# A change to a kernel

A Trainium2 kernel in raw Bass. Each change is traced through the code before it is run; then its result is given, and at the end why.

## The inputs

The reference program's inputs, by name, type and shape:

~~~text
x: float32 [6250, 256]
src: int32 [100000]
dst: int32 [100000]
L0_gnn_W_self: float32 [256, 256]
L0_gnn_W_neigh: float32 [256, 256]
L0_gnn_b: float32 [256]
L0_ffn_gamma: float32 [256]
L0_ffn_beta: float32 [256]
L0_ffn_Wr: float32 [256, 8]
L0_ffn_br: float32 [8]
L0_ffn_W1: float32 [8, 256, 512]
L0_ffn_b1: float32 [8, 512]
L0_ffn_W2: float32 [8, 512, 256]
L0_ffn_b2: float32 [8, 256]
~~~

## The kernel

This version passes the check below. Parts that the changes do not touch are left out, as marked.

~~~python
import math
from contextlib import ExitStack
import concourse.bass as bass
from concourse import mybir
P = 128
F32 = mybir.dt.float32
I32 = mybir.dt.int32
U32 = mybir.dt.uint32
ALU = mybir.AluOpType
ACT = mybir.ActivationFunctionType
AX = mybir.AxisListType
EPS = 1e-5
GT = 4
GS = 4
# ... lines 15 to 17 left out
XF = 3
XP = 6
XR = 10
XW = 3
XY = 6
CONSTS = 18
# ... lines 24 to 29 stand in the diff
TILE_GAP = 1.75
BLOCK_STEPS = {"turn": (0, 0), "copy": (1, 0), "product": (2, 1), "x1": (3, 1), "root": (3, 1), "normal": (4, 2),
# ... lines 32 to 34 left out
TILE_STEPS = {"turn": (0, 0), "copy": (1, 0), "hidden": (2, 1), "bias": (3, 1), "gelu": (3, 1), "result": (4, 2),
              "weigh": (5, 2), "add": (9, 5)}
DENSE_STEPS = {"hidden": 0, "bias": 1, "gelu": 1, "result": 2, "sum": 3}
def plan(NB, NG, NE):
    done_at = []
# ... lines 40 to 43 left out
    late = NB - 3
    block_at = {step: [] for step in BLOCK_STEPS}
# ... lines 46 to 54 left out
        for step, at in BLOCK_STEPS.items():
            block_at[step].append(first + at[n >= late])
    placed = [n + 1 - sum(d <= n for d in DENSE_BLOCKS) for n in range(NB)]
    lists = []
# ... lines 59 to 61 left out
    runs, tight, list_of = [], [], []
    at = 0.0
# ... lines 64 to 67 left out
    at = 0.0
    for c, (n, upto) in enumerate(lists):
        ready = max(block_at["scatter"][n], block_at["list"][n]) + 2
        for j in range(len(tight), upto):
# ... lines 72 to 74 left out
            at = max(at + (gap if tight[-1] else TILE_GAP), ready)
            list_of.append(c)
            runs.append((at + TILE_STEPS["hidden"][tight[-1]], True, j))
    order = []
    dense_at = {step: [] for step in DENSE_STEPS}
    tile_at = {step: [] for step in TILE_STEPS}
    slot = 0
    for at, is_tile, i in sorted(runs):
        slot = max(slot + 1, math.ceil(at))
        order.append((is_tile, i))
        if is_tile:
            for step, off in TILE_STEPS.items():
                tile_at[step].append(slot - TILE_STEPS["hidden"][tight[i]] + off[tight[i]])
        else:
# ... lines 89 to 95 stand in the diff
    NT = src.shape[1]
    NG = NT // GT
    DK = D // P
    NE, _, H = w1.shape
    HK = H // P
    R = D + 2
    NJ_ALL = (2 * NP + NE * (P - 1)) // P
    CAP = NP + P
# ... lines 104 to 120 stand in the diff
                   for i in range(UNITS - 1))
# ... lines 122 to 127 stand in the diff
    unchecked = {"skip_runtime_bounds_check_because": "worked out on the chip from node numbers, within these bounds"}
    with ExitStack() as ctx:
        def sb(name, shape, dt=F32):
            return ctx.enter_context(nc.sbuf_tensor(name, shape, dt))
        def sem(name):
            return ctx.enter_context(nc.semaphore(name))
        bank = [ctx.enter_context(nc.psum_tensor(f"bank{i}", [P, 512], F32)) for i in range(8)]
        turned_b, hidden_b, result_b, sums_b, product_b, small_b = bank[2:8]
# ... lines 136 to 139 left out
        w1_of = [heap[:, behind + s * DK * H:behind + (s + 1) * DK * H].rearrange("p (k h) -> p k h", k=DK) for s in range(XW)]
# ... lines 141 to 143 left out
        agg = sb("agg", [P, NB + 1, D + 1])
        ring = sb("ring", [P, GS * GT, D + 1])
        onehot = sb("onehot", [P, GS, GT, P])
# ... lines 147 to 157 left out
        upper = sb("upper", [P, P])
# ... lines 159 to 165 stand in the diff
        signs = sb("signs", [P, 2])
        eps_1 = sb("eps_1", [P, 1])
        eps_2 = sb("eps_2", [P, 1])
        empty_row = sb("empty_row", [P, R])
        src_sb = sb("src_sb", [P, NT], I32)
# ... lines 171 to 177 stand in the diff
        in_first = sb("in_first", [P, NG])
        base_f = in_first[0:1, :]
        in_second = sb("in_second", [P, NG])
        n_missed = sb("n_missed", [P, 2])
        missed_i = sb("missed_i", [1, 1], I32)
# ... lines 183 to 188 left out
        xf = [sb(f"xf{s}", [P, D]) for s in range(XF)]
        ff = [sb(f"ff{s}", [P, D]) for s in range(XF)]
        rows = [sb(f"rows{s}", [P, 2, R]) for s in range(XP)]
# ... lines 192 to 212 left out
        fresh = sb("fresh", [1, NE])
        upto = sb("upto", [1, NE + 1])
        handed = sb("handed", [1, NE])
# ... lines 216 to 218 left out
        list_f = sb("list_f", [1, 2, NJ_ALL])
        list_i = sb("list_i", [1, NJ_ALL, 2], I32)
# ... lines 221 to 229 stand in the diff
        y_out = [inside[:, s * D:(s + 1) * D] for s in range(in_scratch)] + [sb(f"y_out{s}", [P, D]) for s in range(in_scratch, XY)]
        small_in, dst_in, src_in, w2_in, b_in = (sem(n) for n in ("small_in", "dst_in", "src_in", "w2_in", "b_in"))
        x_in = [sem(f"x_in{c}") for c in range(LC_N)]
        consts, agg_zero, ring_ones = (sem(n) for n in ("consts", "agg_zero", "ring_ones"))
        var_ready, root_ready, stats_ready, feat_ready = (sem(n) for n in ("var_ready", "root_ready", "stats_ready", "feat_ready"))
        table_out = sem("table_out")
        trash_out = sem("trash_out")
        base_ready, base_bc, miss_sum, miss_bc, miss_ready = (
# ... lines 238 to 240 left out
        hot_ready, summed, added = (sem(n) for n in ("hot_ready", "summed", "added"))
        m_idx, m_gathered, m_hot, m_sum, m_add, edges_done = (
            sem(n) for n in ("m_idx", "m_gathered", "m_hot", "m_sum", "m_add", "edges_done"))
        gate_pe, gate_act, gate_dve, gate_pool, gate_sp = (sem(f"gate_{n}") for n in ("pe", "act", "dve", "pool", "sp"))
        class Pass:
            def __init__(self, name, planned):
                self.planned = planned
                def one(n):
                    return sem(f"{name}_{n}")
                def ring_of(n, depth):
                    return [sem(f"{name}_{n}{s}") for s in range(depth if planned else 1)]
# ... lines 252 to 274 left out
                self.hidden = one("hidden")
                self.biased = one("biased")
# ... lines 277 to 283 stand in the diff
                self.c_choose = one("c_choose")
                self.c_place = one("c_place")
# ... lines 286 to 292 stand in the diff
            def nth(self, n):
                return rank[n] if self.planned else n
            def unit(self, j):
                return unit_of_tile[j] if self.planned else j
            def slot(self, n, depth):
                return n % depth if self.planned else 0
            def use(self, n, depth):
                return n // depth + 1 if self.planned else n + 1
            def freed(self, n, depth):
                return max(n - depth + 1, 0) if self.planned else n
# ... lines 303 to 308 stand in the diff
            return t[bass.ds(b * P, P), :]
        def blocks_in(t, step, ahead=0):
            return [n for n in range(NB) if block_at[step][n] - ahead == t]
        def routed_in(t, step):
            return [n for n in blocks_in(t, step) if n < LAST and n not in DENSE_BLOCKS]
        def tiles_in(t, step, ahead=0):
# ... lines 315 to 322 stand in the diff
        @block.sync
        def _(sp):
            def hold(s, v):
                if isinstance(v, int) and v == 0:
                    return
                sp.wait_ge(s, v)
                if not isinstance(v, int):
                    sp.sem_inc(gate_sp, 1)
# ... lines 331 to 347 left out
            sp.wait_ge(consts, CONSTS)
            sp.dma_start(out[NP:NP + P, :], empty_row[:, 0:D]).then_inc(trash_out, 16)
            sp.dma_start(rows_tab[NE * CAP:NE * CAP + P, :], empty_row[:, :]).then_inc(trash_out, 16)
# ... lines 351 to 364 stand in the diff
                        sp.wait_ge(S.scattered[m % XP], 32 * (m // XP + 1))
                else:
                    sp.wait_ge(S.scattered[0], 32 * (n + 1))
            def close_lists(S, n_lists):
                sp.wait_ge(S.listed, n_lists)
                for e0 in range(0, NE, 4):
                    ends = load_values(mybir.EngineType.SP, end_i[0:1, e0:e0 + 4], NE * CAP - P, **unchecked)
                    for end in ends:
                        sp.dma_start(rows_tab[bass.ds(end, P), :], empty_row[:, :]).then_inc(S.ends_out, 16)
# ... lines 374 to 381 stand in the diff
                w = unit_of_dense[u] % XW
                hold(main.hidden, main.freed(unit_of_dense[u], XW))
                for k in range(DK):
# ... lines 385 to 391 stand in the diff
                w = S.slot(S.unit(j), XW)
                hold(S.hidden, S.freed(S.unit(j), XW))
                e, = load_values(mybir.EngineType.SP, list_i[0:1, bass.ds(j, 1), 0], NE - 1, **unchecked)
                for k in range(DK):
                    sp.dma_start(w1_of[w][:, k, :], w1[bass.ds(e, 1), k * P:(k + 1) * P, :].rearrange("o p h -> p (o h)")).then_inc(S.w1_in[w], 16)
            load_nodes(main, 0, NB - 1)
            seen = -1
            for t in range(END):
                if t in range(1, 2 * HK, 2):
                    k = t // 2
                    sp.wait_ge(summed, t)
                    sp.dma_start(w2_sb[:, k, :, :], w2[:, k * P:(k + 1) * P, :].rearrange("e p d -> p e d")).then_inc(w2_in, 16)
                if t == 2 * HK + 1:
# ... lines 405 to 412 stand in the diff
                for u in early_in(t, "hidden", 2):
                    load_early_w1(u)
                for u in early_in(t, "sum", -1):
# ... lines 416 to 447 stand in the diff
                load_w1_of(again, 0)
# ... lines 449 to 454 stand in the diff
                if isinstance(v, int) and v == 0:
                    return
                pool.wait_ge(s, v)
                if not isinstance(v, int):
                    pool.sem_inc(gate_pool, 1)
            precise = {"allow_small_or_imprecise_dtypes": True}
# ... lines 461 to 467 stand in the diff
            pool.memset(signs[:, 0:1], 0.5).then_inc(consts, 1)
            pool.memset(signs[:, 1:2], -0.5).then_inc(consts, 1)
# ... lines 470 to 476 stand in the diff
            pool.wait_ge(consts, 1)
            pool.affine_select(out=ident[:, :], in_=ones[:, :], compare_op=ALU.is_equal, fill=0.0,
                               base=0, pattern=[[-1, P]], channel_multiplier=1).then_inc(consts, 1)
            pool.affine_select(out=upper[:, :], in_=ones[:, :], compare_op=ALU.is_gt, fill=0.0,
                               base=0, pattern=[[1, P]], channel_multiplier=-1).then_inc(consts, 1)
# ... lines 482 to 485 left out
            def gather(t):
# ... lines 487 to 489 left out
                for i in range(GT):
                    k = g * GT + i
                    pool.indirect_dma_start(ring[:, q * GT + i, 0:D], None, x if t < RAW else table,
                                            bass.IndirectOffsetOnAxis(src_sb[:, k:k + 1], 0)).then_inc(gathered[q], 16)
            def scatter_rows(S, n):
                s = S.slot(S.nth(n), XP)
                hold(S.second, S.nth(n) + 1)
                hold(S.rows_set, S.nth(n) + 1)
# ... lines 498 to 514 stand in the diff
            pool.wait_ge(ring_ones, 1)
            for c in range(LC_N - 2):
                if c < RAW:
                    gather(c)
# ... lines 519 to 539 stand in the diff
                    pool.wait_ge(m_idx, t + 1)
                    pool.sem_inc(gate_pool, 1)
                    pool.indirect_dma_start(ring[:, 0, 0:D], None, table,
                                            bass.IndirectOffsetOnAxis(idx[:, 0:1], 0)).then_inc(m_gathered, 16)
# ... lines 544 to 554 stand in the diff
                if isinstance(v, int) and v == 0:
                    return
                act.wait_ge(s, v)
                if not isinstance(v, int):
                    act.sem_inc(gate_act, 1)
# ... lines 560 to 626 left out
            def copy_row(S, j):
# ... lines 628 to 631 left out
                for k in range(DK):
                    last = act.activation(row_t[s][:, k, :], turned_b[:, k * P:(k + 1) * P], ACT.Identity,
                                          bias=gb_sb[:, 1, k:k + 1], scale=gb_sb[:, 0, k:k + 1])
                last.then_inc(S.row_copied, 1)
# ... lines 636 to 639 left out
# ... lines 640 to 645 stand in the diff
# ... lines 646 to 657 left out
                for n in blocks_in(t, "root"):
# ... lines 659 to 664 stand in the diff
# ... lines 665 to 680 left out
        def _(pe):
            def hold(s, v):
                if isinstance(v, int) and v == 0:
                    return
                pe.wait_ge(s, v)
                if not isinstance(v, int):
                    pe.sem_inc(gate_pe, 1)
# ... lines 688 to 756 left out
            def count(S, c, n):
                pe.wait_ge(S.acc_set, S.nth(n) + 1)
                if c:
                    pe.wait_ge(S.listed, c)
                issued["count"] += 1
                pe.matmul(small_b[0:1, D + 32:D + 32 + NE], ones[:, 0:1], placed_so_far[:, :], start=True, stop=True).then_inc(S.counted, 1)
# ... lines 763 to 828 left out
            for t in range(END):
# ... lines 830 to 837 left out
                for j in tiles_in(t, "hidden"):
# ... lines 839 to 862 left out
                if t == 3:
                    pe.wait_ge(miss_sum, 1)
                    pe.matmul(small_b[0:1, 0:1], n_missed[:, 0:1], ones[:, 0:1], start=True, stop=True).then_inc(miss_bc, 1)
# ... lines 866 to 877 stand in the diff
# ... lines 878 to 896 left out
        def _(dve):
            def hold(s, v):
                if isinstance(v, int) and v == 0:
                    return
                dve.wait_ge(s, v)
                if not isinstance(v, int):
                    dve.sem_inc(gate_dve, 1)
            links = [0]
            def link(ins):
                links[0] += 1
                ins.then_inc(chain, 1)
                dve.wait_ge(chain, links[0])
# ... lines 909 to 956 left out
            def one_hots(t):
                g, q = NG - 1 - t, t % GS
                if t >= GS:
                    dve.wait_ge(summed, t - GS + 1)
# ... lines 961 to 964 left out
# ... lines 965 to 980 stand in the diff
# ... lines 981 to 989 left out
# ... lines 990 to 998 stand in the diff
                    f, g = NB - 1 - n, NG - 1 - done_at[n]
                    last = dve.tensor_copy(claim[:, f - 1:f], block_i[:, g:g + 1])
# ... lines 1001 to 1028 left out
            def x1_sums(S, n):
                s, s2 = S.slot(n, XF), S.slot(n, 2)
                after = linker(S.c_sum, 2 * n, 2)
# ... lines 1032 to 1051 stand in the diff
                hold(S.scattered[p], 32 * (S.use(S.nth(n), XP) - 1))
                if S.planned and n - 1 in DENSE_BLOCKS:
                    hold(S.normal_turned, n)
                dve.tensor_scalar(rows[p][:, 0, 0:D], x1, nmv[s2][:, 0:1], nscale[s2][:, 0:1],
                                  ALU.subtract, ALU.mult).then_inc(S.normal, 1)
# ... lines 1057 to 1070 left out
            def slots(S, n, b):
# ... lines 1072 to 1075 left out
                after(dve.tensor_tensor(chosen_place[:, :, :], choice[s2][:, :, :],
                                        places[:, :].unsqueeze(1).broadcast_to([P, 2, NE]), ALU.mult))
# ... lines 1078 to 1084 stand in the diff
            def hand_out(S, c, first, upto_n, whole):
                k = upto_n - first
# ... lines 1087 to 1092 stand in the diff
                else:
# ... lines 1094 to 1109 left out
                after(dve.tensor_reduce(list_f[:, 1, 0:k], reach[:, 0:k, :], AX.X, ALU.add))
# ... lines 1111 to 1116 stand in the diff
                hold(S.result, S.freed(u, 2))
# ... lines 1118 to 1120 left out
                                  ALU.add).then_inc(S.biased, 1)
# ... lines 1122 to 1128 stand in the diff
                dve.tensor_scalar(y[:, :], y[:, :], row[S.slot(j, XR)][:, D:D + 1], None, ALU.mult).then_inc(S.y_set, 1)
            dense_hidden_b, dense_result_b = (hidden_b, bank[0]), (result_b, bank[1])
            def dense_shares(n, first):
# ... lines 1132 to 1137 left out
                after(dve.tensor_scalar(spread[0][:, :], choice[s][:, 0, :], two_shares[:, 0:1], None, ALU.mult))
# ... lines 1139 to 1145 stand in the diff
                                         op0=ALU.mult, op1=ALU.add).then_inc(d_sum, 1)
                dve.wait_ge(d_sum, 2 * u + 1)
                dve.wait_ge(main.result, unit_of_dense[u] + 1)
                dve.scalar_tensor_tensor(out=y, in0=result_b[:, 0:D], scalar=spread[1][:, e:e + 1], in1=y,
                                         op0=ALU.mult, op1=ALU.add).then_inc(d_sum, 1)
            def dense_bias(e):
                if e == 0:
                    dve.wait_ge(main.result, UNITS)
                if e >= 2:
                    dve.wait_ge(d_result, e - 1)
                dve.wait_ge(d_hidden, e + 1)
# ... lines 1157 to 1163 stand in the diff
                dve.wait_ge(d_sum, 2 * (EARLY + e) + 1)
                dve.wait_ge(d_result, e + 1)
                dve.scalar_tensor_tensor(out=y, in0=dense_result_b[e % 2][:, 0:D], scalar=spread[1][:, e:e + 1], in1=y,
                                         op0=ALU.mult, op1=ALU.add).then_inc(d_sum, 1)
            of_tile, window_of = {}, {}
            for t in range(END):
# ... lines 1170 to 1181 left out
                if t == 3:
# ... lines 1183 to 1189 stand in the diff
                    if u == 0:
                        dve.wait_ge(b_in, 32)
                    hidden_bias(main, unit_of_dense[u], u % NE)
                for j in tiles_in(t, "bias"):
                    dve.wait_ge(main.listed, list_of[j] + 1)
                    of_tile[j] = expert(j)
                    hidden_bias(main, main.unit(j), of_tile[j])
                for n in blocks_in(t, "list"):
# ... lines 1198 to 1203 stand in the diff
                    choose(main, n)
                for e in dense_in(t):
                    dense_bias(e)
                    if e == 0:
# ... lines 1208 to 1213 stand in the diff
                    if u % NE == 0:
# ... lines 1215 to 1218 left out
                if 1 <= t <= NG:
                    hold(main.sums_turned, len([n for n in range(LAST) if block_at["turn"][n] <= t]))
# ... lines 1221 to 1241 stand in the diff
                def finish_again(n):
# ... lines 1243 to 1255 left out
                dve.wait_ge(again.listed, 1)
# ... lines 1257 to 1262 stand in the diff
    import concourse.bacc as bacc
# ... lines 1264 to 1269 left out
        whole = np.full(e_pad, fill, a.dtype)
# ... lines 1271 to 1291 left out
~~~

## The check

Each version is built for the chip and then run in the instruction-level simulator with its race detector on. The run must end, and the outputs must be finite and agree with the reference within bounds. A version can fail by a data race, a semaphore race, a deadlock, NaN or inf, wrong values, a read of memory that it has not written, or a refusal by the build. The simulator fills memory that was never written with NaN and refuses most reads of bytes that still belong to an earlier tile.

## Change 1, to the kernel above

~~~diff
--- before.py
+++ after.py
@@ -24,6 +24,8 @@
 RAW = 4
 DENSE_BLOCKS = (0, 3, 6, 9)
 DENSE_GAP = (1.25, 2.4)
+MERGE_CLAIMS = ((32, 12), (40, 16), (46, 24))
+MERGE_BUFFERS = 5
 FIRST_LIST = 8
 LIST_STEP = 4
 FINISH_GAP = 3.45
@@ -89,7 +91,16 @@
             for step, off in DENSE_STEPS.items():
                 dense_at[step].append(slot + off)
     tile_at["add"] = [max(tile_at["add"][:j + 1]) for j in range(len(tight))]
-    return done_at, block_at, dense_at, lists, tile_at, list_of, order
+    merges = []
+    at = 0
+    for n, upto in (*MERGE_CLAIMS, (NB - 2, NB - 2)):
+        c = [n for n, _ in lists].index(n)
+        at = max(at, tile_at["add"][lists[c][1] - 1] + 4)
+        for m in range(len(merges) and merges[-1][0] + 1, upto + 1):
+            if m not in DENSE_BLOCKS:
+                merges.append((m, c, at if c < len(lists) - 1 and at < NG else None))
+                at += 2
+    return done_at, block_at, dense_at, lists, tile_at, list_of, order, merges
 def build(nc, x, src, dst, w_self, w_neigh, b_gnn, gamma, beta, w_r, b_r, w1, b1, w2, b2, out):
     NP, D = x.shape
     NB = NP // P
@@ -104,17 +115,19 @@
     first_of = [sum(CHUNKS[:c]) for c in range(len(CHUNKS) + 1)]
     LC_N = len(CHUNKS)
     assert first_of[-1] == NB and NG % GS == 0 and NJ_ALL <= P and DK == 2 and NE == 8
-    done_at, block_at, dense_at, lists, tile_at, list_of, order = plan(NB, NG, NE)
+    done_at, block_at, dense_at, lists, tile_at, list_of, order, merges = plan(NB, NG, NE)
     NJ = len(list_of)
     EARLY = NE * len(DENSE_BLOCKS)
     UNITS = EARLY + NJ
+    merge_buffer = [i % 2 if at is not None else i % MERGE_BUFFERS for i, (n, c, at) in enumerate(merges)]
+    merge_use = [merge_buffer[:i].count(merge_buffer[i]) for i in range(len(merges))]
+    STAGE_MERGES = len([at for n, c, at in merges if at is not None])
     unit_of_tile = [order.index((True, j)) for j in range(NJ)]
     unit_of_dense = [order.index((False, u)) for u in range(EARLY)]
     rank = [n - sum(d < n for d in DENSE_BLOCKS) for n in range(NB)]
     for d, n in enumerate(DENSE_BLOCKS):
         assert dense_at["sum"][NE * d] < block_at["choose"][n + 2]
         assert d < 1 or dense_at["hidden"][NE * d - 1] <= block_at["copy_normal"][n]
-        assert d < 2 or dense_at["sum"][NE * (d - 1) - 1] < block_at["x1"][n]
     for step, of_tile in (("hidden", "hidden"), ("bias", "bias"), ("gelu", "gelu"), ("result", "result"), ("sum", "weigh")):
         slots_of = [tile_at[of_tile][i] if is_tile else dense_at[step][i] for is_tile, i in order]
         assert all(slots_of[i] < slots_of[i + 1] or order[i][0] and order[i + 1][0] and slots_of[i] == slots_of[i + 1]
@@ -122,6 +135,7 @@
     DENSE = max(block_at["router"][NB - 1], tile_at["hidden"][-1] + 1)
     END = max(tile_at["add"][-1] + 1, DENSE + NE + 1)
     table = nc.dram_tensor("feature_table", [NP, D], F32, kind="Internal").ap()
+    node_rows = nc.dram_tensor("node_rows", [2 * NP + P, D], F32, kind="Internal").ap()
     rows_tab = nc.dram_tensor("expert_rows", [NE * CAP + P, R], F32, kind="Internal").ap()
     def load_values(engine, row, most, **check):
         return nc.values_load_multi_w_load_instructions(row, engines=[engine], min_val=0, max_val=most, **check)[1]
@@ -159,7 +173,7 @@
         ones = sb("ones", [P, P])
         iota = sb("iota", [P, P])
         iota_p = sb("iota_p", [P, 1])
-        node_i = sb("node_i", [P, NB], I32)
+        node_i = sb("node_i", [P, NB, 2], I32)
         caps = sb("caps", [P, NE + 1])
         rows_128 = sb("rows_128", [1, P])
         half = sb("half", [P, 2])
@@ -171,7 +185,6 @@
         dst_i = sb("dst_i", [P, NT], I32)
         inside = sb("inside", [P, NT])
         target = sb("target", [P, NT])
-        missed = sb("missed", [P, NT])
         idx = sb("idx", [P, 1], I32)
         base_i = sb("base_i", [P, NG], I32)
         block_i = sb("block_i", [1, NG], I32)
@@ -221,9 +234,14 @@
         end_i = sb("end_i", [1, NE], I32)
         spread = [sb(f"spread{c}", [P, NE]) for c in range(2)]
         two_shares = sb("two_shares", [P, 2])
-        acc = [dst_i[:, a * D:(a + 1) * D].bitcast(F32) for a in range(2)]
-        dense_t = dst_i[:, 2 * D:2 * D + DK * P].bitcast(F32).rearrange("p (k t) -> p k t", k=DK)
+        dense_t = dst_i[:, 0:DK * P].bitcast(F32).rearrange("p (k t) -> p k t", k=DK)
         assert 2 * D + DK * P <= NT
+        pair = sb("pair", [P, 2 * D])
+        ring_flat = ring[:, :, :].rearrange("p a b -> p (a b)")
+        merge_b = [dst_i[:, DK * P:DK * P + 2 * D].bitcast(F32), pair[:, :]]
+        merge_b += [ring_flat[:, k * 2 * D:(k + 1) * 2 * D] for k in range(MERGE_BUFFERS - 2)]
+        snap = sb("snap", [1, len(MERGE_CLAIMS), NE])
+        late = sb("late", [1, len(MERGE_CLAIMS) + 1])
         row = [sb(f"row{s}", [P, R]) for s in range(XR)]
         row_t = [sb(f"row_t{s}", [P, DK, P]) for s in range(2)]
         in_scratch = NT // D
@@ -277,7 +295,7 @@
                 self.gelu = one("gelu")
                 self.result = one("result")
                 self.y_set = one("y_set")
-                self.y_added = one("y_added")
+                self.y_put = ring_of("y_put", 2)
                 self.c_degree = one("c_degree")
                 self.c_sum = one("c_sum")
                 self.c_scale = one("c_scale")
@@ -286,7 +304,6 @@
                 self.c_list = one("c_list")
                 self.c_y = one("c_y")
                 self.node_in = ring_of("node_in", XF)
-                self.x1_out = ring_of("x1_out", XF)
                 self.scattered = ring_of("scattered", XP)
                 self.row_in = ring_of("row_in", XR)
                 self.w1_in = ring_of("w1_in", XW)
@@ -303,6 +320,9 @@
         main, again = Pass("p", True), Pass("r", False)
         d_hidden, d_biased, d_gelu, d_result, d_sum, d_share, d_out = (
             sem(n) for n in ("d_hidden", "d_biased", "d_gelu", "d_result", "d_sum", "d_share", "d_out"))
+        halved, merged = sem("halved"), sem("merged")
+        merge_sems = [(s, 16) for s in x_in] + [(sem(f"merge_out{k}"), 0) for k in range(2 * MERGE_BUFFERS - len(x_in))]
+        merge_in, merge_out = merge_sems[:MERGE_BUFFERS], merge_sems[MERGE_BUFFERS:]
         LAST = NB - 1
         block = ctx.enter_context(nc.Block())
         def nodes(t, b):
@@ -315,8 +335,18 @@
             return [j for j in range(NJ) if tile_at[step][j] - ahead == t]
         def early_in(t, step, ahead=0):
             return [u for u in range(EARLY) if dense_at[step][u] - ahead == t]
-        def stores_of(slot, n):
-            return len([m for m in range(n + 1) if m % XF == slot and m not in DENSE_BLOCKS])
+        def merges_in(t, ahead=0):
+            return [i for i in range(STAGE_MERGES) if merges[i][2] - ahead == t]
+        def merges_beside(e):
+            return range(STAGE_MERGES + 3 * e, min(STAGE_MERGES + 3 * (e + 1), len(merges)))
+        def tiles_put(hold, S, count):
+            if S.planned:
+                for k in range(2):
+                    hold(S.y_put[k], 16 * ((count + 1 - k) // 2))
+            else:
+                hold(S.y_put[0], 16 * count)
+        def x1_of(S, n):
+            return agg[:, NB - 1 - n, 0:D] if S.planned else agg[:, bass.ds(n, 1), 0:D].rearrange("p o d -> p (o d)")
         def dense_in(t):
             return [e for e in range(NE) if DENSE + e == t]
         list_at = {n: c for c, (n, upto_n) in enumerate(lists)}
@@ -351,14 +381,25 @@
             sp.wait_ge(table_out, 16 * LC_N)
             def load_nodes(S, n, b):
                 s = S.slot(n, XF)
-                hold(S.normal, S.freed(n, XF))
-                hold(S.x1_out[s], 16 * (stores_of(s, n - 1) if S.planned else n))
+                hold(S.x1_set, S.freed(n, XF))
                 sp.dma_start(xf[s][:, :], nodes(x, b)).then_inc(S.node_in[s], 16)
                 sp.dma_start(ff[s][:, :], nodes(table, b)).then_inc(S.node_in[s], 16)
-            def store_x1(S, n, b):
-                s = S.slot(n, XF)
-                hold(S.x1_set, n + 1)
-                sp.dma_start(nodes(out, b), xf[s][:, :]).then_inc(S.x1_out[s], 16)
+            def load_pair(i):
+                n, c, at = merges[i]
+                k = merge_buffer[i]
+                if k >= 2:
+                    sp.wait_ge(summed, NG)
+                out_sem, base = merge_out[k]
+                sp.wait_ge(out_sem, base + 16 * merge_use[i])
+                tiles_put(hold, main, lists[c][1])
+                b = NB - 1 - n
+                in_sem, _ = merge_in[k]
+                sp.dma_start(merge_b[k], node_rows[2 * P * b:2 * P * (b + 1), :].rearrange("(p c) d -> p (c d)", c=2)).then_inc(in_sem, 16)
+            def store_merged(i):
+                k = merge_buffer[i]
+                sp.wait_ge(merged, i + 1)
+                out_sem, _ = merge_out[k]
+                sp.dma_start(nodes(out, NB - 1 - merges[i][0]), merge_b[k][:, 0:D]).then_inc(out_sem, 16)
             def all_placed(S, n):
                 if S.planned:
                     for m in range(max(rank[n] - XP + 1, 0), rank[n] + 1):
@@ -374,8 +415,7 @@
                 sp.wait_ge(S.ends_out, 16 * NE)
             def load_w1(e):
                 w = (UNITS + e) % XW
-                hold(main.hidden, min(UNITS + e - XW + 1, UNITS))
-                hold(d_hidden, max(e - XW + 1, 0))
+                hold(main.hidden, UNITS + e - XW + 1)
                 for k in range(DK):
                     sp.dma_start(w1_of[w][:, k, :], w1[e, k * P:(k + 1) * P, :]).then_inc(main.w1_in[w], 16)
             def load_early_w1(u):
@@ -385,7 +425,7 @@
                     sp.dma_start(w1_of[w][:, k, :], w1[u % NE, k * P:(k + 1) * P, :]).then_inc(main.w1_in[w], 16)
             def load_rows(S, j):
                 s = S.slot(j, XR)
-                hold(S.y_added, 16 * S.freed(j, XR))
+                tiles_put(hold, S, S.freed(j, XR))
                 at, = load_values(mybir.EngineType.SP, list_i[0:1, bass.ds(j, 1), 1], NE * CAP, **unchecked)
                 sp.dma_start(row[s][:, :], rows_tab[bass.ds(at, P), :]).then_inc(S.row_in[s], 16)
             def load_w1_of(S, j):
@@ -405,8 +445,10 @@
                     sp.wait_ge(summed, t)
                     sp.dma_start(b1_sb[:, :, :], b1).then_inc(b_in, 16)
                     sp.dma_start(b2_sb[:, :, :], b2.broadcast_to([P, NE * D]).rearrange("p (e d) -> p e d", e=NE)).then_inc(b_in, 16)
-                for n in routed_in(t, "store"):
-                    store_x1(main, n, NB - 1 - n)
+                for i in merges_in(t, -1):
+                    store_merged(i)
+                for i in merges_in(t, 2):
+                    load_pair(i)
                 for n in blocks_in(t, "turn", 2):
                     if n:
                         load_nodes(main, n, NB - 1 - n)
@@ -416,32 +458,40 @@
                     if u % NE == NE - 1:
                         d = u // NE
                         sp.wait_ge(d_sum, 2 * (u + 1))
-                        sp.dma_start(nodes(out, NB - 1 - DENSE_BLOCKS[d]), acc[d % 2]).then_inc(d_out, 16)
+                        sp.dma_start(nodes(out, NB - 1 - DENSE_BLOCKS[d]), x1_of(main, DENSE_BLOCKS[d])).then_inc(d_out, 16)
                 for j in tiles_in(t, "hidden", 2):
                     load_w1_of(main, j)
                 for j in tiles_in(t, "turn", 2):
                     c = list_of[j]
                     if c > seen:
+                        sp.wait_ge(trash_out, 32)
                         all_placed(main, lists[c][0])
                         if c == len(lists) - 1:
                             close_lists(main, c + 1)
                         sp.wait_ge(main.listed, c + 1)
                         seen = c
                     load_rows(main, j)
-            for e in range(NE):
+            for e in range(XW):
                 load_w1(e)
+            for i in range(STAGE_MERGES, len(merges) + 3):
+                if i < len(merges):
+                    load_pair(i)
+                if i >= STAGE_MERGES + 3:
+                    store_merged(i - 3)
             sp.wait_ge(d_sum, 2 * (EARLY + NE))
-            sp.dma_start(nodes(out, 0), xf[LAST % XF][:, :]).then_inc(d_out, 16)
+            sp.dma_start(nodes(out, 0), agg[:, 0, 0:D]).then_inc(d_out, 16)
+            for k, (out_sem, base) in enumerate(merge_out):
+                sp.wait_ge(out_sem, base + 16 * merge_buffer.count(k))
             sp.wait_ge(trash_out, 32)
             sp.wait_ge(d_out, 16 * (len(DENSE_BLOCKS) + 1))
+            sp.wait_ge(miss_ready, 1)
             n_miss = sp.value_load(missed_i[0:1, 0:1], min_val=0, max_val=2 * NT * P)
             with sp.If(n_miss > 0):
+                sp.dma_start(dst_i[:, :], dst).then_inc(dst_in, 16)
                 sp.wait_ge(edges_done, 1)
                 load_nodes(again, 0, 0)
-                store_x1(again, 0, 0)
                 with sp.Fori(1, NB) as n:
                     load_nodes(again, n, n)
-                    store_x1(again, n, n)
                 all_placed(again, NB - 1)
                 close_lists(again, 1)
                 load_rows(again, 0)
@@ -449,6 +499,17 @@
                 with sp.Fori(1, NJ_ALL) as j:
                     load_rows(again, j)
                     load_w1_of(again, j)
+                def merge_again(n):
+                    in_sem, _ = merge_in[0]
+                    out_sem, base = merge_out[0]
+                    sp.dma_start(merge_b[0], node_rows[bass.ds(n * (2 * P), 2 * P), :].rearrange("(p c) d -> p (c d)", c=2)).then_inc(in_sem, 16)
+                    hold(merged, n + (len(merges) + 1))
+                    sp.dma_start(nodes(out, n), merge_b[0][:, 0:D]).then_inc(out_sem, 16)
+                    hold(out_sem, n * 16 + (base + 16 * (merge_buffer.count(0) + 1)))
+                sp.wait_ge(again.y_put[0], 16 * NJ_ALL)
+                merge_again(0)
+                with sp.Fori(1, NB) as n:
+                    merge_again(n)
         @block.gpsimd
         def _(pool):
             def hold(s, v):
@@ -461,7 +522,7 @@
             pool.memset(ones[:, :], 1.0).then_inc(consts, 1)
             pool.iota(iota[:, :], [[1, P]], base=0, channel_multiplier=0, **precise).then_inc(consts, 1)
             pool.iota(iota_p[:, :], [[0, 1]], base=0, channel_multiplier=1, **precise).then_inc(consts, 1)
-            pool.iota(node_i[:, :], [[P, NB]], base=0, channel_multiplier=1).then_inc(consts, 1)
+            pool.iota(node_i[:, :, :], [[2 * P, NB], [1, 2]], base=0, channel_multiplier=2).then_inc(consts, 1)
             pool.iota(caps[:, :], [[CAP, NE + 1]], base=0, channel_multiplier=0, **precise).then_inc(consts, 1)
             pool.iota(rows_128[:, :], [[P, P]], base=0, channel_multiplier=0, **precise).then_inc(consts, 1)
             pool.memset(half[:, :], 0.5).then_inc(consts, 1)
@@ -470,7 +531,7 @@
             pool.memset(eps_1[:, :], EPS).then_inc(consts, 1)
             pool.memset(eps_2[:, :], EPS * EPS).then_inc(consts, 1)
             pool.memset(empty_row[:, 0:D + 1], 0.0).then_inc(consts, 1)
-            pool.iota(empty_row[:, D + 1:R].bitcast(I32), [[0, 1]], base=NP, channel_multiplier=1).then_inc(consts, 1)
+            pool.iota(empty_row[:, D + 1:R].bitcast(I32), [[0, 1]], base=2 * NP, channel_multiplier=1).then_inc(consts, 1)
             pool.memset(placed_so_far[:, :], 0.0).then_inc(consts, 1)
             pool.memset(handed[:, :], 0.0).then_inc(consts, 1)
             pool.memset(upto[:, :], 0.0).then_inc(consts, 1)
@@ -498,17 +559,21 @@
                 for c in range(2):
                     pool.indirect_dma_start(rows_tab, bass.IndirectOffsetOnAxis(slot_i[s][:, c:c + 1], 0),
                                             rows[s][:, c, :], None).then_inc(S.scattered[s], 16)
-            def x1_stored(S, n):
+            def put_rows(S, j):
                 if S.planned:
-                    for s in range(XF):
-                        pool.wait_ge(S.x1_out[s], 16 * stores_of(s, n))
+                    tiles_put(hold, S, max(j - 1, 0))
+                    if list_of[j] == len(lists) - 1:
+                        tiles_put(hold, S, j)
                 else:
-                    pool.wait_ge(S.x1_out[0], 16 * (n + 1))
-            def add_rows(S, j):
-                hold(S.y_added, 16 * j)
+                    hold(S.y_put[0], 16 * j)
                 hold(S.y_set, j + 1)
-                pool.indirect_dma_start(out, bass.IndirectOffsetOnAxis(row[S.slot(j, XR)][:, D + 1:R].bitcast(I32), 0),
-                                        y_out[S.slot(j, XY)][:, :], None, compute_op=ALU.add).then_inc(S.y_added, 16)
+                pool.indirect_dma_start(node_rows, bass.IndirectOffsetOnAxis(row[S.slot(j, XR)][:, D + 1:R].bitcast(I32), 0),
+                                        y_out[S.slot(j, XY)][:, :], None).then_inc(S.y_put[S.slot(j, 2)], 16)
+            def add_pair(i):
+                k = merge_buffer[i]
+                in_sem, base = merge_in[k]
+                pool.wait_ge(in_sem, base + 16 * (merge_use[i] + 1))
+                pool.tensor_tensor(merge_b[k][:, 0:D], merge_b[k][:, 0:D], merge_b[k][:, D:2 * D], ALU.add).then_inc(halved, 1)
             cleared = NB + 1 - (LC_N - 2) * LC
             clear(0, cleared)
             pool.wait_ge(src_in, 16)
@@ -519,21 +584,20 @@
                 pool.wait_ge(stats_ready, c + 2)
                 clear(cleared + c * LC, cleared + (c + 1) * LC)
             pool.wait_ge(table_out, 16 * LC_N)
-            seen = -1
             for t in range(END):
                 if RAW <= t < NG:
                     gather(t)
                 for n in routed_in(t, "scatter"):
                     scatter_rows(main, n)
                 for j in tiles_in(t, "add"):
-                    if list_of[j] > seen:
-                        seen = list_of[j]
-                        x1_stored(main, lists[seen][0])
-                        pool.wait_ge(trash_out, 32)
-                    add_rows(main, j)
-            pool.wait_ge(main.y_added, 16 * NJ)
+                    put_rows(main, j)
+            for i in range(STAGE_MERGES, len(merges)):
+                add_pair(i)
+            pool.wait_ge(miss_ready, 1)
             n_miss = pool.value_load(missed_i[0:1, 0:1], min_val=0, max_val=2 * NT * P)
             with pool.If(n_miss > 0):
+                pool.wait_ge(dst_in, 32)
+                pool.memset(ring[:, 0, D:D + 1], 1.0).then_inc(ring_ones, 1)
                 with pool.Fori(0, NT) as t:
                     pool.wait_ge(m_sum, NB * t + 1)
                     pool.tensor_copy(idx[:, 0:1], src_sb[:, bass.ds(t, 1)]).then_inc(m_idx, 1)
@@ -544,11 +608,10 @@
                 scatter_rows(again, 0)
                 with pool.Fori(1, NB) as n:
                     scatter_rows(again, n)
-                x1_stored(again, NB - 1)
-                add_rows(again, 0)
+                put_rows(again, 0)
                 with pool.Fori(1, NJ_ALL) as j:
-                    add_rows(again, j)
-                pool.wait_ge(again.y_added, 16 * NJ_ALL)
+                    put_rows(again, j)
+                pool.wait_ge(again.y_put[0], 16 * NJ_ALL)
         @block.scalar
         def _(act):
             def hold(s, v):
@@ -640,6 +703,11 @@
             def dense_gelu(e):
                 act.wait_ge(d_biased, e + 1)
                 act.activation(hid[e % 2], hid[e % 2], ACT.Gelu).then_inc(d_gelu, 1)
+                if e + XW < NE:
+                    w = (UNITS + e) % XW
+                    act.wait_ge(d_hidden, e + 1)
+                    for k in range(DK):
+                        act.dma_start(w1_of[w][:, k, :], w1[e + XW, k * P:(k + 1) * P, :]).then_inc(main.w1_in[w], 16)
             for t in range(END):
                 for n in blocks_in(t, "copy"):
                     copy_sums(main, n)
@@ -659,6 +727,7 @@
                     root(main, n)
                 for n in routed_in(t, "second"):
                     second_row(main, n)
+            act.wait_ge(miss_ready, 1)
             n_miss = act.value_load(missed_i[0:1, 0:1], min_val=0, max_val=2 * NT * P)
             with act.If(n_miss > 0):
                 act.wait_ge(edges_done, 1)
@@ -866,12 +935,13 @@
             pe.wait_ge(miss_ready, 1)
             n_miss = pe.value_load(missed_i[0:1, 0:1], min_val=0, max_val=2 * NT * P)
             with pe.If(n_miss > 0):
+                pe.wait_ge(ring_ones, 2)
                 with pe.Fori(0, NT) as t:
                     pe.wait_ge(m_gathered, 16 * (t + 1))
                     pe.sem_inc(gate_pe, 1)
                     with pe.Fori(0, NB) as w:
                         pe.wait_ge(m_hot, NB * t + w + 1)
-                        pe.wait_ge(m_add, NB * t + w + 1)
+                        pe.wait_ge(m_add, NB * t + w + 2)
                         pe.matmul(bank[0][:, 0:D + 1], onehot[:, 0, 0, :], ring[:, 0, :],
                                   start=True, stop=True).then_inc(m_sum, 1)
                 pe.wait_ge(edges_done, 1)
@@ -965,16 +1035,15 @@
             dve.wait_ge(consts, CONSTS)
             link(dve.tensor_copy(base_i[:, :], product_b[:, 0:NG]))
             by_group = inside[:, :].rearrange("p (g t) -> p g t", t=GT)
-            low = missed[:, :].bitcast(I32)
-            dve.tensor_scalar(low, dst_i[:, :], P - 1, None, ALU.bitwise_and)
             link(dve.tensor_tensor(by_group, dst_i[:, :].rearrange("p (g t) -> p g t", t=GT),
                                    base_i[:, :].unsqueeze(2).broadcast_to([P, NG, GT]), ALU.subtract))
+            dve.tensor_scalar(dst_i[:, :], dst_i[:, :], P - 1, None, ALU.bitwise_and)
             link(dve.tensor_scalar(target[:, :], inside[:, :], float(P), None, ALU.is_lt))
             link(dve.scalar_tensor_tensor(out=inside[:, :], in0=inside[:, :], scalar=0.0, in1=target[:, :],
                                           op0=ALU.is_ge, op1=ALU.mult))
             raw_scales(0)
             raw_scales(1)
-            link(dve.scalar_tensor_tensor(out=target[:, :], in0=low, scalar=1.0, in1=inside[:, :],
+            link(dve.scalar_tensor_tensor(out=target[:, :], in0=dst_i[:, :], scalar=1.0, in1=inside[:, :],
                                           op0=ALU.add, op1=ALU.mult))
             link(dve.tensor_scalar(target[:, :], target[:, :], -1.0, None, ALU.add))
             one_hots(0)
@@ -990,9 +1059,6 @@
             def claims():
                 link(dve.tensor_scalar(inside[:, :], inside[:, :], -1.0, 1.0, ALU.mult, ALU.add))
                 link(dve.tensor_reduce(n_missed[:, 0:1], inside[:, :], AX.X, ALU.add))
-                link(dve.scalar_tensor_tensor(out=missed[:, :], in0=dst_i[:, :], scalar=1.0, in1=inside[:, :],
-                                              op0=ALU.add, op1=ALU.mult))
-                link(dve.tensor_scalar(missed[:, :], missed[:, :], -1.0, None, ALU.add))
                 link(dve.tensor_reduce(fine[:, 0:1], down, AX.X, ALU.add))
                 link(dve.tensor_tensor(n_missed[0:1, 0:1], n_missed[0:1, 0:1], fine[:, 0:1], ALU.add))
                 for n in range(NB - 1):
@@ -1032,20 +1098,14 @@
                 hold(S.produced, n + 1)
                 after(dve.scalar_tensor_tensor(out=xf[s][:, :], in0=product_b[:, D:2 * D], scalar=ninv[s2][:, 0:1], in1=xf[s][:, :],
                                                op0=ALU.mult, op1=ALU.add))
-                x1 = xf[s][:, :]
-                if S.planned and n in DENSE_BLOCKS:
-                    d = DENSE_BLOCKS.index(n)
-                    x1 = acc[d % 2]
-                    hold(d_out, 16 * max(d - 1, 0))
+                x1 = x1_of(S, n)
                 dve.tensor_tensor(x1, xf[s][:, :], product_b[:, 0:D], ALU.add).then_inc(S.x1_set, 1)
                 hold(S.x1_set, n + 1)
                 after(dve.bn_stats(nstats[s2][:, :], x1))
                 dve.bn_aggr(nmv[s2][:, :], nstats[s2][:, :]).then_inc(S.moments, 1)
             def normal(S, n):
                 s2, p = S.slot(n, 2), S.slot(S.nth(n), XP)
-                x1 = xf[S.slot(n, XF)][:, :]
-                if S.planned and n in DENSE_BLOCKS:
-                    x1 = acc[DENSE_BLOCKS.index(n) % 2]
+                x1 = x1_of(S, n)
                 after = linker(S.c_scale, n, 1)
                 hold(S.root, n + 1)
                 after(dve.reciprocal(nscale[s2][:, :], nscale[s2][:, :]))
@@ -1078,7 +1138,7 @@
                 dve.tensor_tensor(placed_so_far[:, :], placed_so_far[:, :], both[s2][:, :], ALU.add).then_inc(S.acc_set, 1)
                 after(dve.tensor_reduce(slot_f[:, :], chosen_place[:, :, :], AX.X, ALU.add))
                 dve.tensor_copy(slot_i[s][:, :], slot_f[:, :])
-                dve.tensor_copy(rows[s][:, :, D + 1].bitcast(I32), node_i[:, bass.ds(b, 1)].broadcast_to([P, 2]))
+                dve.tensor_copy(rows[s][:, :, D + 1].bitcast(I32), node_i[:, bass.ds(b, 1), :].rearrange("p o c -> p (o c)"))
                 hold(S.shared, n + 1)
                 dve.scalar_tensor_tensor(out=rows[s][:, :, D], in0=signs[:, :], scalar=share[s2][:, 0:1], in1=half[:, :],
                                          op0=ALU.mult, op1=ALU.add).then_inc(S.rows_set, 1)
@@ -1087,6 +1147,8 @@
                 after = linker(S.c_list, 12 * c, 12)
                 dve.wait_ge(S.counted, c + 1)
                 counts = small_b[0:1, D + 32:D + 32 + NE]
+                if S.planned and lists[c][0] in [m for n, m in MERGE_CLAIMS]:
+                    dve.tensor_copy(snap[:, [m for n, m in MERGE_CLAIMS].index(lists[c][0]), :], counts)
                 if whole:
                     dve.tensor_tensor(end_i[:, :], counts, caps[0:1, 0:NE], ALU.add)
                     after(dve.tensor_scalar(full_i[:, :], counts, float(P - 1), None, ALU.add))
@@ -1111,6 +1173,22 @@
                 after(dve.scalar_tensor_tensor(out=list_f[:, 1, 0:k], in0=rows_128[:, 0:k], scalar=tile_0[:, 0:1], in1=list_f[:, 1, 0:k],
                                                op0=ALU.add, op1=ALU.add))
                 dve.tensor_scalar(list_i[:, first:upto_n, 1], list_f[:, 1, 0:k], float(NE * CAP), None, ALU.min).then_inc(S.listed, 1)
+            def merge_claim(k):
+                link(dve.scalar_tensor_tensor(out=fresh[:, :], in0=handed[:, :], scalar=float(P), in1=snap[:, k, :],
+                                              op0=ALU.mult, op1=ALU.is_lt))
+                link(dve.tensor_reduce(late[:, k:k + 1], fresh[:, :], AX.X, ALU.add))
+                if k == len(MERGE_CLAIMS) - 1:
+                    link(dve.tensor_reduce(late[:, k + 1:k + 2], late[:, 0:k + 1], AX.X, ALU.add))
+                    dve.tensor_tensor(missed_i[:, :], late[:, k + 1:k + 2], n_missed[0:1, 1:2], ALU.add).then_inc(miss_ready, 1)
+            def add_pair(i):
+                k = merge_buffer[i]
+                in_sem, base = merge_in[k]
+                dve.wait_ge(in_sem, base + 16 * (merge_use[i] + 1))
+                dve.tensor_tensor(merge_b[k][:, 0:D], merge_b[k][:, 0:D], merge_b[k][:, D:2 * D], ALU.add).then_inc(halved, 1)
+            def add_x1(i):
+                m = merge_b[merge_buffer[i]][:, 0:D]
+                dve.wait_ge(halved, i + 1)
+                dve.tensor_tensor(m, m, x1_of(main, merges[i][0]), ALU.add).then_inc(merged, 1)
             def expert(j):
                 return load_values(mybir.EngineType.DVE, list_i[0:1, bass.ds(j, 1), 0], NE - 1, **unchecked)[0]
             def hidden_bias(S, u, e):
@@ -1122,7 +1200,7 @@
             def weighted(S, j, e):
                 y = y_out[S.slot(j, XY)]
                 after = linker(S.c_y, j, 1)
-                hold(S.y_added, 16 * S.freed(j, XY))
+                tiles_put(hold, S, S.freed(j, XY))
                 hold(S.result, S.unit(j) + 1)
                 after(dve.tensor_tensor(y[:, :], result_b[:, 0:D], b2_sb[:, bass.ds(e, 1), :].rearrange("p o d -> p (o d)"),
                                         ALU.add))
@@ -1139,7 +1217,7 @@
                 after(dve.scalar_tensor_tensor(out=spread[1][:, :], in0=choice[s][:, 1, :], scalar=two_shares[:, 1:2],
                                                in1=spread[0][:, :], op0=ALU.mult, op1=ALU.add))
             def early_sum(u):
-                y, e = acc[u // NE % 2], u % NE
+                y, e = x1_of(main, DENSE_BLOCKS[u // NE]), u % NE
                 if u:
                     dve.wait_ge(d_sum, 2 * u)
                 dve.scalar_tensor_tensor(out=y, in0=b2_sb[:, e, :], scalar=spread[1][:, e:e + 1], in1=y,
@@ -1157,7 +1235,7 @@
                 dve.tensor_tensor(hid[e % 2], dense_hidden_b[e % 2][:, :].rearrange("p (k t) -> p k t", k=HK),
                                   b1_sb[:, e, :].unsqueeze(2).broadcast_to([P, HK, P]), ALU.add).then_inc(d_biased, 1)
             def dense_sum(e):
-                y = xf[LAST % XF][:, :]
+                y = x1_of(main, LAST)
                 dve.wait_ge(d_sum, 2 * (EARLY + e))
                 dve.scalar_tensor_tensor(out=y, in0=b2_sb[:, e, :], scalar=spread[1][:, e:e + 1], in1=y,
                                          op0=ALU.mult, op1=ALU.add).then_inc(d_sum, 1)
@@ -1183,7 +1261,7 @@
                     claims()
                 if t == 5:
                     dve.wait_ge(miss_bc, 1)
-                    dve.tensor_copy(missed_i[:, :], small_b[0:1, 0:1]).then_inc(miss_ready, 1)
+                    link(dve.tensor_copy(n_missed[0:1, 1:2], small_b[0:1, 0:1]))
                 for n in blocks_in(t, "normal"):
                     normal(main, n)
                 for u in early_in(t, "bias"):
@@ -1198,6 +1276,8 @@
                     if n in list_at:
                         c = list_at[n]
                         hand_out(main, c, lists[c - 1][1] if c else 0, lists[c][1], c == len(lists) - 1)
+                        if n in [n for n, m in MERGE_CLAIMS]:
+                            merge_claim([n for n, m in MERGE_CLAIMS].index(n))
                 for n in routed_in(t, "slots"):
                     slots(main, n, NB - 1 - n)
                 for n in blocks_in(t, "choose"):
@@ -1208,6 +1288,8 @@
                         dense_shares(LAST, 3 * len(DENSE_BLOCKS))
                 for e in dense_in(t - 1):
                     dense_sum(e)
+                    for i in merges_beside(e):
+                        add_x1(i)
                 for n in blocks_in(t, "x1"):
                     x1_sums(main, n)
                 for u in early_in(t, "sum"):
@@ -1221,21 +1303,31 @@
                     add_sums(t - 1, window_of.pop(t - 1))
                 for n in blocks_in(t, "turn"):
                     degrees(main, n, NB - 1 - n)
+                for i in merges_in(t):
+                    add_pair(i)
+                    add_x1(i)
+            for i in range(min(STAGE_MERGES + 3 * NE, len(merges)), len(merges)):
+                add_x1(i)
             n_miss = dve.value_load(missed_i[0:1, 0:1], min_val=0, max_val=2 * NT * P)
             with dve.If(n_miss > 0):
-                dve.wait_ge(main.y_added, 16 * NJ)
+                dve.wait_ge(dst_in, 32)
+                dve.tensor_copy(target[:, :], dst_i[:, :])
+                for b in range(NB):
+                    last = dve.memset(agg[:, b, :], 0.0)
+                last.then_inc(m_add, 1)
+                dve.wait_ge(m_add, 2)
                 with dve.Fori(0, NT) as t:
                     with dve.Fori(0, NB) as w:
                         dve.wait_ge(m_sum, NB * t + w + 1)
-                        dve.tensor_scalar(onehot[:, 0, 0, :], iota[:, :], missed[:, bass.ds(t, 1)], None,
+                        dve.tensor_scalar(onehot[:, 0, 0, :], iota[:, :], target[:, bass.ds(t, 1)], None,
                                           ALU.is_equal).then_inc(m_hot, 1)
                         dve.wait_ge(m_hot, NB * t + w + 1)
-                        m = missed[:, bass.ds(t, 1)]
+                        m = target[:, bass.ds(t, 1)]
                         dve.tensor_scalar(m, m, float(-P), None, ALU.add)
                         dve.wait_ge(m_sum, NB * t + w + 2)
                         a = agg[:, bass.ds(w, 1), :].rearrange("p o d -> p (o d)")
                         dve.tensor_tensor(a, a, bank[0][:, 0:D + 1], ALU.add).then_inc(m_add, 1)
-                        dve.wait_ge(m_add, NB * t + w + 2)
+                        dve.wait_ge(m_add, NB * t + w + 3)
                 dve.memset(placed_so_far[:, :], 0.0)
                 dve.memset(handed[:, :], 0.0).then_inc(edges_done, 1)
                 dve.wait_ge(edges_done, 1)
@@ -1257,6 +1349,16 @@
                 tile_again(0)
                 with dve.Fori(1, NJ_ALL) as j:
                     tile_again(j)
+                def merge_again(n):
+                    in_sem, base = merge_in[0]
+                    m = merge_b[0]
+                    hold(in_sem, n * 16 + (base + 16 * (merge_buffer.count(0) + 1)))
+                    dve.tensor_tensor(m[:, 0:D], m[:, 0:D], m[:, D:2 * D], ALU.add).then_inc(halved, 1)
+                    hold(halved, n + (len(merges) + 1))
+                    dve.tensor_tensor(m[:, 0:D], m[:, 0:D], x1_of(again, n), ALU.add).then_inc(merged, 1)
+                merge_again(0)
+                with dve.Fori(1, NB) as n:
+                    merge_again(n)
 def kernel(x, src, dst, L0_gnn_W_self, L0_gnn_W_neigh, L0_gnn_b, L0_ffn_gamma, L0_ffn_beta, L0_ffn_Wr, L0_ffn_br,
            L0_ffn_W1, L0_ffn_b1, L0_ffn_W2, L0_ffn_b2):
     import numpy as np
~~~

### Trace

1. Hunks in order.
   - Constants and `plan`: `MERGE_CLAIMS`, `MERGE_BUFFERS`, and `merges` as (block, list, slot or None).
   - `build` head: `merge_buffer`, `merge_use`, `STAGE_MERGES`, with one assertion dropped. DRAM gains `node_rows` [2NP+128, D].
   - SBUF: `node_i` becomes [P, NB, 2]. `missed` and `acc` go. `pair`, `merge_b`, `snap` and `late` arrive, and `dense_t` moves to `dst_i` 0:256.
   - Semaphores: `y_added` becomes `y_put` (two deep), `x1_out` goes, `halved` and `merged` arrive, and `x_in` is reused with base 16.
   - SP: node loads wait on `x1_set`; `load_pair`, `store_merged` and `merge_again` are new.
   - Pool: a two-column iota, plain scatters `put_rows`, and `add_pair`.
   - ACT: it loads dense w1 for e+3. PE: `ring_ones` 2 and `m_add` +1.
   - DVE: x1 lives in `agg`, `dst_i` is masked in place, and `snap`, `merge_claim`, `add_x1` and a full rebuild in the miss path are new.

2. Space. `DK == 2` gives D = 256, and `assert 2 * D + DK * P <= NT` gives NT >= 768. Removing `missed` frees at least 3072 bytes. `pair` adds 2048, `node_i` 4*NB (NB <= 60 from `NJ_ALL <= P`, so at most 240), `snap` 96 and `late` 16. The total shrinks. `merge_b[0]` covers 256:768 of `dst_i`, inside NT. The ring has 16*257 = 4112 elements and three buffers take 1536. Semaphores: -4 +1 +2 +(10-LC_N), a change of 9-LC_N. The absolute total cannot be formed.

3. Row numbers. `iota` gives 256b + 2p + c. The load of `node_rows[2P*b:2P*(b+1)]` as "(p c) d" puts row 256b+2p+c in partition p, half c. `rows[s][:, :, D+1]` is [P,2], as is the rearranged `node_i`. Values stay below 2^24, so even the fp32 path of VectorE would be exact. Padding carries 2*NP+p, the last 128 rows of `node_rows`. `CONSTS` still counts the same instructions.

4. Scatter order. `tiles_put(count)` waits for 16*((count+1)//2) on semaphore 0 and 16*(count//2) on semaphore 1. Count 5 gives 48 and 32: tiles 0,2,4 and 1,3. `put_rows(j)` waits for count j-1, so tile j-2, which used the same semaphore, has landed. No semaphore has two of these DMAs in flight, as the Trainium skill's DMA page asks. Can tiles j-1 and j both write the trash rows? In the last list `tiles_put(hold, S, j)` serialises them. An earlier list with fewer full tiles than planned would hold null tiles at `NE * CAP`, and two neighbouring ones would overlap. Whether that occurs depends on left-out plan lines, so it stays possible.

5. x1 in `agg`. Does the write meet the transpose read of the same sums? `hold(S.produced, n + 1)` comes before it, and the product follows the turn and copy. Column D is not written. Could later edge sums hit that block? Turns follow `done_at`, and `claims()` counts violations into the miss value. xf is now refilled after `x1_set`: x1 is the last reader of xf, because `bn_stats` and `normal` read `agg`. The dense early sums and the last block also use `agg`, and their stores wait on `d_sum`.

6. Masking in place. The subtraction reading full `dst_i` is inside `link`, then `bitwise_and` overwrites it, and two links plus the raw scales pass before the reader. The later reader of full numbers, in `claims`, is removed. The miss path reloads `dst`, with `dst_in` going to 32. SP issues that after waiting on every `merge_out` and on `d_out`, so no store still reads `agg` or `dst_i` when DVE clears `agg`.

7. Stage merges. Two buffers, slots 2 apart: merge i loads at at-2, adds at at, stores at at+1. Merge i+2 loads no earlier than at+2, after that store was issued, and waits for `base + 16 * merge_use`. For i = 0 the bound is base: 16 on a reused `x_in`, already met. The load waits on tiles whose add slot is at least four earlier, so Pool's put is two slots behind the load. No cycle appears.

8. Mixed increments of `halved`. DVE increments for i < STAGE_MERGES, Pool afterwards. Could Pool's arrive early? Pool needs `merge_in` of merge STAGE_MERGES, loaded after SP's loop, and that loop contains `store_merged` for every stage merge (slot below NG, so at+1 < END). The stage increments are complete by then.

9. Tail merges. `load_pair(i)` may require all tiles put, while DVE at t = DENSE+1 already waits in `add_x1(STAGE_MERGES)`. Does DVE still owe a weighted tile? DENSE is at least hidden[-1]+1. A tight tile weighs at hidden+1, at or before DENSE. A loose one weighs at hidden+3, possibly DENSE+2, which would deadlock. The tight choice is in left-out lines; tiles after the edge stream are evidently meant as tight. Puts on Pool at hidden+4 need nothing further from DVE.

10. Buffers in the tail. SP at step i loads i, then stores i-3. Load i needs the store of i-5, issued at step i-2. The ring buffers wait for `summed` NG. DVE progress needs w1: SP loads e = 0..2 before any pair, and the holds reach UNITS-2..UNITS. ACT loads e = 3..7 after `d_hidden` e-2, when the slot is free. SP therefore does not load w1 for the dense units after that.

11. Claims. `snap` is taken at lists 12, 16, 24 and compared at 32, 40, 46. Whether 46 is in `lists` stands in left-out lines, as does the wait after the `handed` update. `late[:, 0:3]` reduces into column 3 of a width-4 tensor. `missed_i` is written once, with `miss_ready`; SP, ACT, Pool and PE wait on it. DVE's own load has no such wait, but `dense_sum` waits on `d_sum` increments issued later on DVE. Too small a claim would read unwritten `node_rows`; the margin of 20 or more blocks makes that unlikely. An earlier PE wait on `miss_ready` could now hang; none is printed.

12. Miss path counts. Before the change PE's first wait was `m_add` 1, and DVE expected 2 after one add, so one increment pre-exists. The clear adds one: PE waits +2, DVE +3, consistent. Pool restores the ones column and PE waits for `ring_ones` 2. `merge_again` waits for `halved` and `merged` at len(merges)+1+n, and for out at base+16*(count+1+n), matching the increments.

13. Weighing. No certain fault was found. The riskiest new access is the paired load from `node_rows` against unordered scatters. It closes with `tiles_put(hold, main, lists[c][1])`, plus the serial puts of the last list. Remaining risks are null tiles in early lists, the tail wait of step 9 and the unseen list positions. The forecast is a pass.

Verdict before the run: it passes the check (chance of passing: 72 in 100).

### Result

The version passed the check.

## Why change 1 passed

A near version failed with a data race:

~~~text
RaceCondition: Single-core race (core 0)
WRITE(node_rows) without proper synchronization with prior op WRITE(node_rows) that updates p_y_put1 to 640, but this WRITE only waited on p_y_put1 >= 624. Both are SDMA packets (numbered per (queue, engine) ring, over the whole run, in the order their producers registered them): prior is packet #919 on SWDGE queue 0 (qPoolDynamic) engine 8; current is packet #924 on SWDGE queue 0 (qPoolDynamic) engine 0: different SDMA engines of one queue, and nothing but a waited semaphore orders packets across engines. Remedy: wait the earlier DMA's semaphore before issuing the later one, or keep every pac [cut]
[cut]
~~~

From that version to this one:

~~~diff
--- before.py
+++ after.py
@@ -562,5 +562,7 @@
             def put_rows(S, j):
                 if S.planned:
-                    hold(S.y_put[j % 2], 16 * (j // 2))
+                    tiles_put(hold, S, max(j - 1, 0))
+                    if list_of[j] == len(lists) - 1:
+                        tiles_put(hold, S, j)
                 else:
                     hold(S.y_put[0], 16 * j)
~~~

The easiest place to break is the change from `compute_op=ALU.add` scatters, serialised by `hold(S.y_added, 16 * j)`, to plain scatters that may overlap. Real rows are distinct, since each (node, choice) has its own row of `node_rows`. Padding is not distinct: `empty_row` carries `2 * NP` plus the partition, so a null tile, and the tail of a partly filled one, writes the same last 128 rows.

The near version waited with `hold(S.y_put[j % 2], 16 * (j // 2))`. For tile 80 that covers even tiles up to 78. Tile 79 had earlier waited for `p_y_put1` at 16 * 39 = 624, and its own put takes it to 640. The message names these two values, so the pair is tiles 79 and 80, very likely in the last list on the shared rows. On Pool `tiles_put(hold, S, max(j - 1, 0))` adds nothing to that wait. The line that matters is `tiles_put(hold, S, j)` under `list_of[j] == len(lists) - 1`, which for j = 80 waits for 640 on both semaphores.

The rule comes from the message and agrees with the Trainium skill's DMA page: only a waited semaphore orders packets across engines. No printed merge reads the trash rows, so harm to the output from the near race is unlikely; not run on a chip.

The trace in hindsight. The forecast was right. Step 4 decided it: it computed what `tiles_put` waits for, asked whether "tiles j-1 and j both write the trash rows", and closed that for the last list with `tiles_put(hold, S, j)`. It named null tiles only; the tails of partly filled tiles reach the same rows. Step 7's reused `x_in` for `merge_out` rests on the unprinted LC_N, step 9's tight tail tiles were a guess, and step 11 left open whether 46 is in `lists`. The run settles for this input that no tail deadlock occurs, that the claims build, and that no early-list null tiles collided. The miss path of steps 6 and 12 is not shown to have run.

To carry over. When serial accumulating scatters become overlapping plain ones, list which destination rows two neighbouring DMAs can share, padding rows included, and check that a full-count wait on the immediately preceding DMA stands wherever they can.
